# A change to a kernel

A Trainium2 kernel in raw Bass. Each change is traced through the code before it is run; then its result is given, and at the end why.

## The inputs

From the reference program:

~~~python
kernel_name = 'mk_seq_preln_d1_jaxref_r4_61c83c'
_drawn_inputs = setup_inputs
def setup_inputs(seed: int=0):
    np.random.seed(seed)
    _w = jnp.asarray
    def _L0_attn_setup():
        import jax, jax.numpy as jnp
        import numpy as np
        D_MODEL = 256
        N_HEADS = 16
        D_HEAD = D_MODEL // N_HEADS
        B, T = (2, 512)
        EPS = 1e-05
        key = jax.random.key(seed)
        ks = jax.random.split(key, 5)
        s = 1.0 / np.sqrt(D_MODEL)
        return {'x': jax.random.normal(ks[0], (B, T, D_MODEL), dtype=jnp.float32), 'W_q': jax.random.normal(ks[1], (D_MODEL, D_MODEL), dtype=jnp.float32) * s, 'W_k': jax.random.normal(ks[2], (D_MODEL, D_MODEL), dtype=jnp.float32) * s, 'W_v': jax.random.normal(ks[3], (D_MODEL, D_MODEL), dtype=jnp.float32) * s, 'W_o': jax.random.normal(ks[4], (D_MODEL, D_MODEL), dtype=jnp.float32) * s, 'gn_weight': jnp.ones((D_MODEL,), dtype=jnp.float32), 'gn_bias': jnp.zeros((D_MODEL,), dtype=jnp.float32)}
    _L0_attn_in = _L0_attn_setup()
    def _L0_ffn_setup():
        import jax, jax.numpy as jnp
        import numpy as np
        E = 8
        TOPK = 2
        PRIME = 11
        HASH_OFF = 7919
        N_SHARED = 1
        key = jax.random.key(seed)
        ks = jax.random.split(key, 8)
        B, T, C, Hs, Hr = (4, 2048, 256, 512, 256)
        sc = lambda k, shape, fan: jax.random.normal(k, shape, jnp.float32) * fan ** (-0.5)
        return {'x': jax.random.normal(ks[0], (B, T, C), jnp.float32), 't_emb': jax.random.normal(ks[1], (B, C), jnp.float32), 'sw1': sc(ks[2], (C, Hs), C), 'sb1': jnp.zeros((Hs,), jnp.float32), 'sw3': sc(ks[3], (C, Hs), C), 'sb3': jnp.zeros((Hs,), jnp.float32), 'sw2': sc(ks[4], (Hs, C), Hs), 'sb2': jnp.zeros((C,), jnp.float32), 'w1': sc(ks[5], (E, C, Hr), C), 'b1': jnp.zeros((E, Hr), jnp.float32), 'w2': sc(ks[6], (E, Hr, C), Hr), 'b2': jnp.zeros((E, C), jnp.float32)}
    _L0_ffn_in = _L0_ffn_setup()
    _d = {'L0_attn_x': _L0_attn_in['x'], 'L0_attn_W_q': _L0_attn_in['W_q'], 'L0_attn_W_k': _L0_attn_in['W_k'], 'L0_attn_W_v': _L0_attn_in['W_v'], 'L0_attn_W_o': _L0_attn_in['W_o'], 'L0_attn_gn_weight': _L0_attn_in['gn_weight'], 'L0_attn_gn_bias': _L0_attn_in['gn_bias'], 'L0_ffn_t_emb': _L0_ffn_in['t_emb'], 'L0_ffn_sw1': _L0_ffn_in['sw1'], 'L0_ffn_sb1': _L0_ffn_in['sb1'], 'L0_ffn_sw3': _L0_ffn_in['sw3'], 'L0_ffn_sb3': _L0_ffn_in['sb3'], 'L0_ffn_sw2': _L0_ffn_in['sw2'], 'L0_ffn_sb2': _L0_ffn_in['sb2'], 'L0_ffn_w1': _L0_ffn_in['w1'], 'L0_ffn_b1': _L0_ffn_in['b1'], 'L0_ffn_w2': _L0_ffn_in['w2'], 'L0_ffn_b2': _L0_ffn_in['b2']}
    _x0 = _d['L0_attn_x']
    _d['L0_attn_x'] = jax.random.normal(jax.random.fold_in(jax.random.key(seed), 1), (4, 1024, 256), dtype=_x0.dtype)
    del _x0
    return _d
def setup_inputs(seed=0):
    import zlib
    import numpy as np
    out = dict(_drawn_inputs(seed))
    spreads = {'L0_attn_gn_weight': (1.0, 0.2),
     'L0_attn_gn_bias': (0.0, 0.1),
     'L0_ffn_sb1': (0.0, 0.375),
     'L0_ffn_sb3': (0.0, 0.393),
     'L0_ffn_sb2': (0.0, 0.1),
     'L0_ffn_b1': (0.0, 0.503),
     'L0_ffn_b2': (0.0, 0.341)}
    factors = {}
    for name, (base, spread) in spreads.items():
        noise = np.random.default_rng([zlib.crc32(name.encode()), seed]).standard_normal(out[name].shape)
        drawn = base * np.exp(spread * noise) if base else spread * noise
        out[name] = jnp.asarray(drawn.astype(out[name].dtype))
    for name, factor in factors.items():
        out[name] = (out[name] * factor).astype(out[name].dtype)
    return out
~~~

## The kernel

This version passes the check below. Parts that the changes do not touch are left out, as marked.

~~~python
from contextlib import ExitStack
import concourse.bass as bass
from concourse import mybir
F32 = mybir.dt.float32
F32R = mybir.dt.float32r
ALU = mybir.AluOpType
ACT = mybir.ActivationFunctionType
P = 128
NBATCH, T, D = 4, 1024, 256
CB = D // P
NH, DH = 16, 16
EPS = 1e-5
SUPER = 256
NSUP = T // SUPER
TILES = SUPER // P
CH = 64
CPS = SUPER // CH
CPB = T // CH
GROUPS = NH * DH // P
PAIRS = 4
NE = 8
HS, HR = 512, 256
MS, MR = HS // P, HR // P
HALF = T // 2
ORDER = [NE - 1] + list(range(NE - 1))
MASK_COLS = dict(ident=(0, P), blockmask=(P, 2 * P), headmean=(2 * P, 3 * P), causal=(3 * P, 3 * P + CH),
                  parity=(3 * P + CH, 3 * P + CH + 2))
MASK_W = 3 * P + CH + 2
class SplitWeight:
    def __init__(self, nc, ctx, name, shape, lo_first=False):
        if not lo_first:
            self.hi = ctx.enter_context(nc.sbuf_tensor(name + "_hi", shape, F32R))
        with nc.sbuf_tensor(name + "_raw", shape, F32) as self.raw:
            pass
        self.lo = ctx.enter_context(nc.sbuf_tensor(name + "_lo", shape, F32R))
        if lo_first:
            self.hi = ctx.enter_context(nc.sbuf_tensor(name + "_hi", shape, F32R))
# ... lines 38 to 40 left out
def ahead(b, s, k):
    return b + (s + k) // NSUP, (s + k) % NSUP
def moe_retention(nc, xa, xs, wattn, gnw, gnb, sw1, sw3, sw2, w1, w2, sb1, sb3, b1, sb2, b2, decay, masks, out):
    x1_dram = nc.dram_tensor("x1_scratch", [NBATCH, P, NE * D], F32).ap()
    last = NBATCH - 1
    with ExitStack() as ctx:
        def sem(name):
            return ctx.enter_context(nc.semaphore(name))
        banks = [ctx.enter_context(nc.psum_tensor(f"bank{i}", [P, 512], F32)) for i in range(8)]
        p_bank, s_bank, y_bank = banks[0:2], banks[2], banks[3:5]
# ... lines 51 to 57 stand in the diff
        sw1_split = SplitWeight(nc, ctx, "sw1", [P, CB, HS])
        sw3_split = SplitWeight(nc, ctx, "sw3", [P, CB, HS])
        wo_split = SplitWeight(nc, ctx, "wo", [P, 1, CB, D])
        msk = sb("msk", [P, MASK_W])
# ... lines 62 to 85 left out
        with ExitStack() as phase1:
            def sb1_(name, shape, dt=F32):
                return sb(name, shape, dt, phase1)
            y0 = sb1_("y0", [P, GROUPS, SUPER])
            yT = sb1_("yT", [P, GROUPS, T])
            yn = sb1_("yn", [P, GROUPS, T])
            yhi = sb1_("yhi", [P, GROUPS, T], F32R)
            ylo = sb1_("ylo", [P, GROUPS, T], F32R)
            xin = [sb1_(f"xin{i}", [P, TILES, D]) for i in range(NSUP)]
            dec = sb1_("dec", [P, 2, GROUPS, T])
# ... lines 96 to 105 stand in the diff
                vtok[i] = sb1_(f"vtok{i}", [P, TILES, GROUPS, P])
                vexp[i] = sb1_(f"vexp{i}", [P, CPS, GROUPS * PAIRS, 32])
            pm = [sb1_(f"pm{i}", [P, 2 * PAIRS, CH]) for i in range(2)]
            state = [sb1_(f"state{i}", [P, GROUPS, P]) for i in range(2)]
        gf2 = sb("gf2", [P, HALF])
        ehi = [sb(f"ehi{i}", [P, MR, 2 * P], F32R) for i in range(4)]
        elo = [sb(f"elo{i}", [P, MR, 2 * P], F32R) for i in range(4)]
        ghi1 = sb("ghi1", [P, MS, HALF], F32R)
        glo1 = sb("glo1", [P, MS, HALF], F32R)
        xl = sb("xl", [P, NE, D])
        w1_split = SplitWeight(nc, ctx, "w1", [P, NE, CB, HR], lo_first=True)
        x2hi = sb("x2hi", [P, CB, T + P], F32R)
        x2lo = sb("x2lo", [P, CB, T + P], F32R)
        sw2_split = SplitWeight(nc, ctx, "sw2", [P, MS, D])
        w2_split = SplitWeight(nc, ctx, "w2", [P, NE, MR, D])
        ghi = [sb("ghi0", [P, MS, HALF], F32R), ghi1]
        glo = [sb("glo0", [P, MS, HALF], F32R), glo1]
        sil = [sb(f"sil{i}", [P, HALF]) for i in range(2)]
# ... lines 124 to 131 stand in the diff
        wo_hi, wo_lo = wo_split.hi[:, 0], wo_split.lo[:, 0]
        x_landed = [sem(f"x_landed{i}") for i in range(NSUP)]
        w_landed = [sem(f"w{n}_landed") for n in "qkvo"]
        dec0_landed, dec_landed, msk_landed, gn_landed = (sem(n) for n in ("dec0_landed", "dec_landed", "msk_landed", "gn_landed"))
        xres_landed, x1_stored = sem("xres_landed"), sem("x1_stored")
        whi_ready, wlo_ready, cleared, half_set = (sem(n) for n in ("whi_ready", "wlo_ready", "cleared", "half_set"))
        dve_passed, pool_passed = sem("dve_passed"), sem("pool_passed")
# ... lines 139 to 148 stand in the diff
            sem(n) for n in ("y_stats", "gn_aggr", "gn_mean", "gn_dev", "gn_sq", "gn_e", "gn_var"))
        gn_ve, gn_rstd, gn_a, gn_ma, gn_ready = (sem(n) for n in ("gn_ve", "gn_rstd", "gn_a", "gn_ma", "gn_ready"))
        yn_ready, yhi_ready, ylo_ready, o_done, x1_ready = (
            sem(n) for n in ("yn_ready", "yhi_ready", "ylo_ready", "o_done", "x1_ready"))
        w2_landed = sem("w2_landed")
        c2_landed, bias_landed, xl_landed, xr_landed, stored = (
            sem(n) for n in ("c2_landed", "bias_landed", "xl_landed", "xr_landed", "stored"))
        w1_landed, w1_hi, w1_lo = sem("w1_landed"), sem("w1_hi"), sem("w1_lo")
        sw2_landed, sw2_hi, w2_hi, w2_lo = sem("sw2_landed"), sem("sw2_hi"), sem("w2_hi"), sem("w2_lo")
        bias_ready, bias_part = sem("bias_ready"), sem("bias_part")
        ln2_stats, ln2_aggr, ln2_var, ln2_rstd, xn2_ready = (
            sem(n) for n in ("ln2_stats", "ln2_aggr", "ln2_var", "ln2_rstd", "xn2_ready"))
        t2_done, x2hi_ready, x2lo_ready = sem("t2_done"), sem("x2hi_ready"), sem("x2lo_ready")
        h1_done, h3_done, sil_ready, gf_ready, ghi_ready, glo_ready = (
            sem(n) for n in ("h1_done", "h3_done", "sil_ready", "gf_ready", "ghi_ready", "glo_ready"))
# ... lines 164 to 167 left out
        def _(sp):
# ... lines 169 to 228 left out
        def _(pe):
            def split_product(o, w, x, first=True, last=True):
                n = len(w)
                for c in range(n):
                    for j, (l, r) in enumerate(((0, 0), (1, 0), (0, 1))):
                        mm = nc.tensor.matmul(o, w[c][l], x[c][r], start=first and c == 0 and j == 0,
                                              stop=last and c == n - 1 and j == 2)
                return mm
            def transpose_x(b, s):
# ... lines 238 to 242 left out
                for c in range(CB):
                    for t in range(TILES):
                        mm = nc.tensor.transpose(bank[:, c * SUPER + t * P:c * SUPER + (t + 1) * P],
                                                 xin[s][:, t, c * P:(c + 1) * P], ident)
                mm.then_inc(t_done, 1)
            def project(b, s):
# ... lines 249 to 252 left out
                for i, (bank, done) in enumerate(((b_bank, q_done), (c_bank, k_done))):
# ... lines 254 to 261 left out
                    for g in range(GROUPS):
                        w = [(wqkv_split.hi[:, i, c, g * P:(g + 1) * P], wqkv_split.lo[:, i, c, g * P:(g + 1) * P]) for c in range(CB)]
                        mm = split_product(bank[:, g * SUPER:(g + 1) * SUPER], w, x)
# ... lines 265 to 269 left out
                for t in range(TILES):
                    w = [(xhi[:, c, t * P:(t + 1) * P], xlo[:, c, t * P:(t + 1) * P]) for c in range(CB)]
                    mm = split_product(a_bank[:, t * D:(t + 1) * D], w, [(wqkv_split.hi[:, 2, c, :], wqkv_split.lo[:, 2, c, :]) for c in range(CB)])
                mm.then_inc(v_done, 1)
            def k_by_tokens(b, s):
                h = b * NSUP + s
                pe.wait_ge(kT_ready, h + 1)
                pe.wait_ge(qT_ready, h + 1)
                for t in range(TILES):
                    for g in range(GROUPS):
                        o = (t * GROUPS + g) * P
                        mm = nc.tensor.transpose(b_bank[:, o:o + P], kT[s % 2][:, g, t * P:(t + 1) * P], ident)
                mm.then_inc(kt_done, 1)
            def scores(b, s, c):
# ... lines 284 to 295 stand in the diff
                m = s * CPS + c
                if not (isinstance(n, int) and n < 2):
                    pe.wait_ge(y_copied, n - 1)
# ... lines 299 to 307 left out
                for g in range(GROUPS):
                    for p in range(PAIRS):
                        mm = nc.tensor.matmul(y_bank[c % 2][32 * p:32 * p + 32, g * CH:(g + 1) * CH],
# ... lines 311 to 318 left out
                for g in range(GROUPS):
                    mm = nc.tensor.matmul(s_bank[:, g * P:(g + 1) * P], ktok[s % 2][lo:lo + CH, t, g, :],
# ... lines 321 to 323 left out
            def head_means(b):
                pe.wait_ge(kT_ready, (b + 1) * NSUP if isinstance(b, int) and b == last else b * NSUP + (NSUP + 2))
                pe.wait_ge(gn_aggr, b + 1)
                nc.tensor.matmul(c_bank[:, 0:GROUPS], headmean, y_mv[:, :, 0], start=True, stop=True).then_inc(gn_mean, 1)
# ... lines 328 to 330 left out
            def output(b, j, bank):
# ... lines 332 to 335 left out
                for i in range(2):
                    at = (2 * j + i) * P
                    w = [(yhi[:, c, at:at + P], ylo[:, c, at:at + P]) for c in range(CB)]
                    mm = split_product(bank[:, i * D:(i + 1) * D], w, [(wo_hi[:, c, :], wo_lo[:, c, :]) for c in range(CB)])
                mm.then_inc(o_done, 1)
            def step(b, s, norm=False, out=False):
                static = isinstance(b, int)
                g = b * NSUP + s
                more = [not (static and g + k >= NBATCH * NSUP) for k in range(3)]
                if more[1]:
                    project(*ahead(b, s, 1))
                for c in range(CPS):
                    if c == 0:
                        scores(b, s, 0)
                    if c + 1 < CPS:
# ... lines 351 to 380 stand in the diff
                    pe.wait_ge(x2lo_ready, b * 4 + 2)
                elif i == 1:
                    pe.wait_ge(x2lo_ready, b * 4 + 4)
                x = [(x2hi[:, c, half * HALF:(half + 1) * HALF], x2lo[:, c, half * HALF:(half + 1) * HALF]) for c in range(CB)]
                for w13, bank, done, read in ((sw1_split, h1_bank, h1_done, sil_ready), (sw3_split, h3_bank, h3_done, gf_ready)):
                    if i >= 2:
                        pe.wait_ge(read, b * 8 + (i - 1))
                    w = [(w13.hi[:, c, m * P:(m + 1) * P], w13.lo[:, c, m * P:(m + 1) * P]) for c in range(CB)]
                    split_product(bank[m % 2][:], w, x).then_inc(done, 1)
            def expert(b, q):
# ... lines 391 to 397 left out
                for m in range(MR):
                    w = [(w1_split.hi[:, e, c, m * P:(m + 1) * P], w1_split.lo[:, e, c, m * P:(m + 1) * P]) for c in range(CB)]
                    mm = split_product(e_bank[q % 4][:, m * 2 * P:(m + 1) * 2 * P], w, x)
                mm.then_inc(e_done, 1)
            def slot(b, s):
# ... lines 403 to 406 left out
                half, at = s // 4, slice(s % 4 * P, (s % 4 + 1) * P)
# ... lines 408 to 417 left out
                split_product(o_bank[s % 2][:, 0:D], g, w).then_inc(slot_done, 1)
            def experts(b, more):
                for q in range(3):
                    expert(b, q)
                for q in range(3, NE):
                    expert(b, q)
# ... lines 424 to 431 stand in the diff
            transpose_x(0, 0)
            transpose_x(0, 1)
            project(0, 0)
# ... lines 435 to 437 left out
            with pe.Fori(0, NBATCH - 1) as b:
                step(b, 2)
                step(b, 3)
                step(b + 1, 0, norm=True)
# ... lines 442 to 458 stand in the diff
            pe.wait_ge(w2_lo, 3)
            with pe.Fori(0, last) as b:
                experts(b, True)
                for i in range(2 * MS):
# ... lines 463 to 465 left out
        def _(act):
# ... lines 467 to 470 left out
            def copy_v(b, s):
# ... lines 472 to 476 left out
                for f in range(2):
                    for h2 in range(2):
                        last = nc.scalar.activation(dst[64 * h2:64 * h2 + 64, :, f, :, h2, :],
                                                    src[64 * f:64 * f + 64, :, :, h2, :], ACT.Copy)
                last.then_inc(v_copied, 1)
            def copy_k(b, s):
# ... lines 483 to 497 stand in the diff
                if s == 0 and c == 0 and not (isinstance(b, int) and b == 0):
                    act.wait_ge(y0_moved, b)
                dst = y0[:, :, c * CH:(c + 1) * CH] if s == 0 else yT[:, :, (s * CPS + c) * CH:(s * CPS + c + 1) * CH]
                nc.scalar.activation(dst,
                                     y_bank[c % 2][:, 0:GROUPS * CH].rearrange("p (g i) -> p g i", g=GROUPS),
                                     ACT.Copy).then_inc(y_copied, 1)
            def normalise_y(b):
                act.wait_ge(gn_ready, b + 1)
                act.wait_ge(y0_moved, b + 1)
                for g in range(GROUPS):
                    nc.scalar.activation(yn[:, g, :].rearrange("p (s k u) -> p s k u", s=NE, k=CPB),
                                         yT[:, g, :].rearrange("p (k s u) -> p s k u", s=NE, k=CPB),
                                         ACT.Identity, bias=y_b[:, g:g + 1], scale=y_a[:, g:g + 1]).then_inc(yn_ready, 1)
            def high_y(b, g):
                act.wait_ge(yn_ready, b * GROUPS + (g + 1))
                nc.scalar.activation(yhi[:, g, :], yn[:, g, :], ACT.Copy).then_inc(yhi_ready, 1)
            def step(b, s, norm=False, out=False):
                static = isinstance(b, int)
# ... lines 516 to 543 stand in the diff
                es = slice(part * NE // 2, (part + 1) * NE // 2)
                nc.scalar.activation(w1_split.hi[:, es], w1_split.raw[:, es], ACT.Copy).then_inc(w1_hi, 1)
            def high_w2(part):
                if part == 0:
# ... lines 548 to 561 stand in the diff
                if i >= 2:
                    act.wait_ge(gf_ready, b * 8 + (i - 1))
                nc.scalar.activation(sil[i % 2][:], h1_bank[i % 2][:], ACT.Silu, bias=s1b[:, m:m + 1]).then_inc(sil_ready, 1)
            def high_gate(b, i):
                act.wait_ge(gf_ready, b * 8 + (i + 1))
                nc.scalar.activation(ghi[i // MS][:, i % MS, :], gf[i % 3][:], ACT.Copy).then_inc(ghi_ready, 1)
            def experts(b, more):
                for q in range(NE):
# ... lines 570 to 578 left out
                    ge.then_inc(gelu_ready, 1)
                    act.wait_ge(gelu_ready, b * NE + (q + 1))
                    nc.scalar.activation(ehi[expert_buffer(e)][:], hf[q % 2][:], ACT.Copy).then_inc(ehi_ready, 1)
# ... lines 582 to 589 stand in the diff
                act.wait_ge(w_landed[i], 16)
                nc.scalar.activation(wqkv_split.hi[:, i], wqkv_split.raw[:, i], ACT.Copy).then_inc(whi_ready, 1)
                if i == 1:
                    high_x(0, 0)
# ... lines 594 to 602 stand in the diff
            act.wait_ge(sw13_landed, 32)
            for w in (sw1_split, sw3_split):
                nc.scalar.activation(w.hi[:], w.raw[:], ACT.Copy).then_inc(sw13_hi, 1)
            step(0, 1)
            with act.Fori(0, NBATCH - 1) as b:
                step(b, 2)
                step(b, 3)
                step(b + 1, 0, norm=True)
# ... lines 611 to 633 stand in the diff
            act.wait_ge(x1_stored, NBATCH * 16)
            with act.Fori(0, last) as b:
                experts(b, True)
                for i in range(2 * MS):
# ... lines 638 to 642 left out
        def _(dve):
            def passed(s, value):
                dve.wait_ge(s, value)
                dve.sem_inc(dve_passed, 1)
# ... lines 647 to 658 left out
            def ln_apply(b, s):
                h = b * NSUP + s
                dve.wait_ge(ln_rstd, h + 1)
                for t in range(TILES):
# ... lines 663 to 676 stand in the diff
                nc.vector.tensor_tensor(xlo[:].rearrange("p c t -> p (c t)"), t_bank(h)[:],
                                        xhi[:].rearrange("p c t -> p (c t)").bitcast(F32), ALU.subtract).then_inc(xlo_ready, 1)
            def decay_qk(b, s, i):
# ... lines 680 to 682 left out
                nc.vector.tensor_tensor(dst[s % 2][:], bank[:].rearrange("p (g t) -> p g t", g=GROUPS),
                                        dec[:, i, :, s * SUPER:(s + 1) * SUPER], ALU.mult).then_inc(ready, 1)
# ... lines 685 to 706 left out
            def gn_spread(b):
                dve.wait_ge(gn_mean, b + 1)
                nc.vector.tensor_copy(y_mh[:], c_bank[:, 0:GROUPS])
                nc.vector.tensor_tensor(y_d[:], c_bank[:, 0:GROUPS], y_mv[:, :, 0], ALU.subtract).then_inc(gn_dev, 1)
                dve.wait_ge(gn_dev, b + 1)
                nc.vector.tensor_tensor(y_dd[:], y_d[:], y_d[:], ALU.mult).then_inc(gn_sq, 1)
                dve.wait_ge(gn_sq, b + 1)
                nc.vector.tensor_tensor(y_e[:], y_dd[:], y_mv[:, :, 1], ALU.add).then_inc(gn_e, 1)
            def gn_eps(b):
                dve.wait_ge(gn_var, b + 1)
                nc.vector.tensor_scalar(y_ve[:], c_bank[:, 8:8 + GROUPS], EPS, None, ALU.add).then_inc(gn_ve, 1)
            def gn_affine(b):
                dve.wait_ge(gn_rstd, b + 1)
                nc.vector.tensor_tensor(y_a[:], y_r[:], gn_w[:], ALU.mult).then_inc(gn_a, 1)
                dve.wait_ge(gn_a, b + 1)
                nc.vector.tensor_tensor(y_ma[:], y_mh[:], y_a[:], ALU.mult).then_inc(gn_ma, 1)
                dve.wait_ge(gn_ma, b + 1)
                nc.vector.tensor_tensor(y_b[:], gn_b[:], y_ma[:], ALU.subtract).then_inc(gn_ready, 1)
            def low_y(b, g):
                dve.wait_ge(yhi_ready, b * GROUPS + (g + 1))
                nc.vector.tensor_tensor(ylo[:, g, :], yn[:, g, :], yhi[:, g, :].bitcast(F32), ALU.subtract).then_inc(ylo_ready, 1)
            def residual(b, j, bank):
                if j == 0:
                    dve.wait_ge(xres_landed, (b + 1) * 16)
                dve.wait_ge(o_done, b * 4 + (j + 1))
                part = xres[:, 2 * j:2 * j + 2, :].rearrange("p s d -> p (s d)")
                nc.vector.tensor_tensor(part, bank[:], part, ALU.add).then_inc(x1_ready, 1)
            def step(b, s, norm=False, out=False):
                static = isinstance(b, int)
                g = b * NSUP + s
                more = [not (static and g + k >= NBATCH * NSUP) for k in range(3)]
# ... lines 738 to 741 left out
                if more[2]:
                    ln_sums(*ahead(b, s, 2))
                if more[1]:
                    decay_qk(*ahead(b, s, 1), 0)
# ... lines 746 to 793 stand in the diff
                for t in range(4):
                    bs = nc.vector.bn_stats(ln2_st[:, t, :], xl[:, 4 * half + t, :])
                bs.then_inc(ln2_stats, 1)
                passed(ln2_stats, b * 2 + (half + 1))
# ... lines 798 to 800 left out
                dve.wait_ge(ln2_aggr, b * 2 + (half + 1))
                nc.vector.tensor_scalar(ln2_ve[:], ln2_mv[:, :, 1], EPS, None, ALU.add).then_inc(ln2_var, 1)
            def ln2_apply(b, half):
                dve.wait_ge(ln2_rstd, b * 2 + (half + 1))
                for t in range(4):
# ... lines 806 to 821 stand in the diff
                    dve.wait_ge(glo_ready, b * 8 + (i - 2))
                dve.wait_ge(h3_done, b * 8 + (i + 1))
                dve.wait_ge(sil_ready, b * 8 + (i + 1))
                nc.vector.scalar_tensor_tensor(gf[i % 3][:], h3_bank[i % 2][:], s3b[:, m:m + 1], sil[i % 2][:],
                                               ALU.add, ALU.mult).then_inc(gf_ready, 1)
            def low_gate(b, i):
                half, m = i // MS, i % MS
# ... lines 829 to 840 left out
            def experts(b, more):
# ... lines 842 to 844 left out
                for q in range(2, NE):
                    if more and q in (2, 4):
                        ln2_sums(b + 1, q // 2 - 1)
                    low_expert(b, q)
                    if more and q in (2, 4):
# ... lines 850 to 857 stand in the diff
                dve.wait_ge(*hi_done)
                nc.vector.scalar_tensor_tensor(w.flat(w.lo, first, end), w.flat(w.raw, first, end), scale,
                                               w.flat(w.hi, first, end).bitcast(F32), ALU.mult, ALU.subtract).then_inc(w2_lo, 1)
            for i in range(2):
                nc.vector.memset(vexp[i][:], 0.0).then_inc(cleared, 1)
# ... lines 863 to 865 left out
            def low_w(i):
# ... lines 867 to 869 left out
                nc.vector.tensor_tensor(lo, raw, hi.bitcast(F32), ALU.subtract).then_inc(wlo_ready, 1)
# ... lines 871 to 874 left out
            low_w(2)
            dve.wait_ge(msk_landed, 16)
            dve.wait_ge(dec0_landed, 16)
# ... lines 878 to 885 stand in the diff
            step(0, 0)
            step(0, 1)
            with dve.Fori(0, NBATCH - 1) as b:
                step(b, 2)
                step(b, 3)
                step(b + 1, 0, norm=True)
                step(b + 1, 1, out=True)
            step(NBATCH - 1, 2)
            step(NBATCH - 1, 3)
# ... lines 895 to 905 stand in the diff
            low_y(last, 1)
            low_gate(0, 1)
# ... lines 908 to 920 stand in the diff
                low_gate(0, i - 1)
            with dve.Fori(0, last) as b:
                experts(b, True)
                for i in range(2 * MS):
# ... lines 925 to 929 left out
        def _(pool):
            def passed(s, value):
                pool.wait_ge(s, value)
                pool.sem_inc(pool_passed, 1)
# ... lines 934 to 939 left out
            def move_y0(b):
                if not (isinstance(b, int) and b == 0):
# ... lines 942 to 952 stand in the diff
                    move_y0(b)
            def ln2_power(b, half):
                pool.wait_ge(ln2_var, b * 2 + (half + 1))
# ... lines 956 to 974 left out
            def slot_bias_means():
                passed(bias_part, NE + 1)
                nc.gpsimd.tensor_scalar(slot_bias[:], slot_bias[:], 0.25, None, ALU.mult).then_inc(bias_part, 1)
                pool.wait_ge(bias_part, NE + 2)
                nc.gpsimd.tensor_tensor(slot_bias[:], slot_bias[:], sbias[:].unsqueeze(1).broadcast_to([P, NE, D]),
# ... lines 980 to 989 stand in the diff
                low_w(w, sw13_hi, i + 1, 0, CB, sw13_lo)
            with pool.Fori(0, NBATCH - 1) as b:
# ... lines 992 to 1009 left out
def constants():
# ... lines 1011 to 1022 left out
    masks[:, slice(*MASK_COLS["causal"])] = np.tile(time[None, :] >= time[:, None], (2, 1))
# ... lines 1024 to 1063 left out
~~~

## The check

Each version is built for the chip and then run in the instruction-level simulator with its race detector on. The run must end, and the outputs must be finite and agree with the reference within bounds. A version can fail by a data race, a semaphore race, a deadlock, NaN or inf, wrong values, a read of memory that it has not written, or a refusal by the build. The simulator fills memory that was never written with NaN and refuses most reads of bytes that still belong to an earlier tile.

## Change 1, to the kernel above

~~~diff
--- before.py
+++ after.py
@@ -51,7 +51,6 @@
         a_bank, b_bank, c_bank = banks[5:8]
         last_out_bank = (c_bank, y_bank[0], y_bank[1], s_bank)
         h1_bank, h3_bank = (a_bank, p_bank[0]), (b_bank, p_bank[1])
-        t2_bank = (a_bank, b_bank, p_bank[0], p_bank[1])
         e_bank, o_bank = (*y_bank, a_bank, b_bank), (s_bank, c_bank)
         def sb(name, shape, dt=F32, stack=ctx):
             return stack.enter_context(nc.sbuf_tensor(name, shape, dt))
@@ -96,10 +95,12 @@
             wqkv_split = SplitWeight(nc, phase1, "wqkv", [P, 3, CB, D])
             xhi = sb1_("xhi", [P, CB, SUPER], F32R)
             xlo = sb1_("xlo", [P, CB, SUPER], F32R)
-            qexp, keo, qT, kT, ktok, vtok, vexp = ([None, None] for _ in range(7))
+            qexp_hi, qexp_lo, keo_hi, keo_lo, qT, kT, ktok, vtok, vexp = ([None, None] for _ in range(9))
             for i in range(2):
-                qexp[i] = sb1_(f"qexp{i}", [P, CPS, GROUPS, PAIRS, CH])
-                keo[i] = sb1_(f"keo{i}", [P, CPS, GROUPS, 2, CH])
+                qexp_hi[i] = sb1_(f"qexp_hi{i}", [P, CPS, GROUPS, PAIRS, CH], F32R)
+                qexp_lo[i] = sb1_(f"qexp_lo{i}", [P, CPS, GROUPS, PAIRS, CH], F32R)
+                keo_hi[i] = sb1_(f"keo_hi{i}", [P, CPS, GROUPS, 2, CH], F32R)
+                keo_lo[i] = sb1_(f"keo_lo{i}", [P, CPS, GROUPS, 2, CH], F32R)
                 qT[i] = sb1_(f"qT{i}", [P, GROUPS, SUPER])
                 kT[i] = sb1_(f"kT{i}", [P, GROUPS, SUPER])
                 ktok[i] = sb1_(f"ktok{i}", [P, TILES, GROUPS, P])
@@ -124,8 +125,14 @@
         gf = [sb("gf0", [P, HALF]), sb("gf1", [P, HALF]), gf2]
         def const(name):
             return msk[:, slice(*MASK_COLS[name])]
+        def by_chunks(a):
+            return a[:].rearrange("p g (c j) -> p c g j", c=CPS)
         def t_bank(h):
             return p_bank[0] if isinstance(h, int) and h == 1 else a_bank
+        def t2_bank(b, j):
+            if isinstance(b, int) and b == 0:
+                return (a_bank, b_bank, c_bank, c_bank)[j]
+            return (a_bank, b_bank, p_bank[0], p_bank[1])[j]
         def expert_buffer(e):
             return 3 if e == NE - 1 else e % 3
         ident, blockmask, headmean, causal, parity = (const(n) for n in ("ident", "blockmask", "headmean", "causal", "parity"))
@@ -139,10 +146,10 @@
         ln_stats, ln_aggr, ln_var, ln_rstd, xn_ready = (sem(n) for n in ("ln_stats", "ln_aggr", "ln_var", "ln_rstd", "xn_ready"))
         t_done, xhi_ready, xlo_ready = sem("t_done"), sem("xhi_ready"), sem("xlo_ready")
         q_done, k_done, v_done, kt_done = (sem(n) for n in ("q_done", "k_done", "v_done", "kt_done"))
-        keo_ready, y0_moved = sem("keo_ready"), sem("y0_moved")
+        keo_hi_ready, keo_ready, y0_moved = sem("keo_hi_ready"), sem("keo_ready"), sem("y0_moved")
         sw13_landed, sw13_hi, sw13_lo = sem("sw13_landed"), sem("sw13_hi"), sem("sw13_lo")
-        qT_ready, kT_ready, v_copied, ktok_copied, qexp_ready = (
-            sem(n) for n in ("qT_ready", "kT_ready", "v_copied", "ktok_copied", "qexp_ready"))
+        qT_ready, kT_ready, v_copied, ktok_copied, qexp_hi_ready, qexp_lo_ready = (
+            sem(n) for n in ("qT_ready", "kT_ready", "v_copied", "ktok_copied", "qexp_hi_ready", "qexp_lo_ready"))
         sc_done, pm_ready, y_done, y_copied, s_done, s_ready = (
             sem(n) for n in ("sc_done", "pm_ready", "y_done", "y_copied", "s_done", "s_ready"))
         y_stats, gn_aggr, gn_mean, gn_dev, gn_sq, gn_e, gn_var = (
@@ -284,12 +291,13 @@
                 n = (b * NSUP + s) * CPS + c
                 if c == 0:
                     pe.wait_ge(keo_ready, b * NSUP + (s + 1))
-                    pe.wait_ge(qexp_ready, b * NSUP + (s + 1))
+                    pe.wait_ge(qexp_lo_ready, (b * NSUP + (s + 1)) * PAIRS)
                 if not (isinstance(n, int) and n < 2):
                     pe.wait_ge(pm_ready, n - 1)
                 for g in range(GROUPS):
-                    mm = nc.tensor.matmul(p_bank[c % 2][:, g * PAIRS * CH:(g + 1) * PAIRS * CH],
-                                          keo[s % 2][:, c, g, :, :], qexp[s % 2][:, c, g, :, :], start=True, stop=True)
+                    mm = split_product(p_bank[c % 2][:, g * PAIRS * CH:(g + 1) * PAIRS * CH],
+                                       [(keo_hi[s % 2][:, c, g, :, :], keo_lo[s % 2][:, c, g, :, :])],
+                                       [(qexp_hi[s % 2][:, c, g, :, :], qexp_lo[s % 2][:, c, g, :, :])])
                 mm.then_inc(sc_done, 1)
             def retain(b, s, c):
                 n = (b * NSUP + s) * CPS + c
@@ -351,30 +359,41 @@
                         scores(b, s, c + 1)
                     elif more[1]:
                         k_by_tokens(*ahead(b, s, 1))
-                    if out and c == CPS - 1:
+                    if out and c >= 2:
                         output(b - 1, c, c_bank)
                     retain(b, s, c)
                     if c == 0 and more[2]:
                         transpose_x(*ahead(b, s, 2))
-                    if c == 0 and not more[1]:
-                        transpose_x2(0, 0)
+                    if norm and c == 0:
+                        head_means(b - 1)
                     if norm and c == 1:
-                        head_means(b - 1)
-                    if norm and c == 2:
                         head_vars(b - 1)
-                    if out and c < CPS - 1:
+                    if out and c < 2:
                         output(b - 1, c, c_bank)
+                    if not more[1]:
+                        if c == 0:
+                            for j in range(3):
+                                transpose_x2(0, j)
+                        if c == 2:
+                            transpose_x2(0, 3)
+                            pe.wait_ge(c2_landed, 48)
+                            pe.wait_ge(sw13_lo, 2)
+                            shared(0, 0)
                 if out:
                     pe.wait_ge(x1_ready, b * 4)
-            def transpose_x2(b, half):
-                if not (isinstance(b, int) and b == 0) and half == 0:
+            def transpose_x2(b, j):
+                half, c = j // CB, j % CB
+                if isinstance(b, int) and b == 0:
+                    if j == 3:
+                        pe.wait_ge(x2lo_ready, 3)
+                elif j == 0:
                     pe.wait_ge(gelu_ready, b * NE)
-                pe.wait_ge(xn2_ready, b * 2 + (half + 1))
-                for c in range(CB):
-                    for t in range(4):
-                        mm = nc.tensor.transpose(t2_bank[2 * half + c][:, t * P:(t + 1) * P],
-                                                 xl[:, 4 * half + t, c * P:(c + 1) * P], ident)
-                    mm.then_inc(t2_done, 1)
+                if c == 0:
+                    pe.wait_ge(xn2_ready, b * 2 + (half + 1))
+                for t in range(4):
+                    mm = nc.tensor.transpose(t2_bank(b, j)[:, t * P:(t + 1) * P],
+                                             xl[:, 4 * half + t, c * P:(c + 1) * P], ident)
+                mm.then_inc(t2_done, 1)
             def shared(b, i):
                 half, m = i // MS, i % MS
                 if i == 0:
@@ -424,8 +443,8 @@
                     slot(b, q - 3)
                 slot(b, NE - 3)
                 if more:
-                    transpose_x2(b + 1, 0)
-                    transpose_x2(b + 1, 1)
+                    for j in range(4):
+                        transpose_x2(b + 1, j)
                 slot(b, NE - 2)
                 slot(b, NE - 1)
             pe.wait_ge(msk_landed, 16)
@@ -442,17 +461,15 @@
                 step(b + 1, 1, out=True)
             step(NBATCH - 1, 2)
             step(NBATCH - 1, 3)
-            transpose_x2(0, 1)
+            pe.wait_ge(x2lo_ready, 4)
             head_means(last)
-            pe.wait_ge(c2_landed, 48)
-            pe.wait_ge(sw13_lo, 2)
-            shared(0, 0)
+            shared(0, 1)
             head_vars(last)
-            for i in range(1, MS):
+            for i in range(2, MS + 1):
                 shared(0, i)
             for j in range(4):
                 output(last, j, last_out_bank[j])
-            for i in range(MS, 2 * MS):
+            for i in range(MS + 1, 2 * MS):
                 shared(0, i)
             pe.wait_ge(x1_ready, NBATCH * 4)
             pe.wait_ge(w1_lo, 4)
@@ -483,15 +500,14 @@
                 h = b * NSUP + s
                 act.wait_ge(kt_done, h + 1)
                 nc.scalar.activation(ktok[s % 2][:].rearrange("p t g n -> p (t g n)"), b_bank[:], ACT.Copy).then_inc(ktok_copied, 1)
-            def spread_q(b, s, pairs):
-                h = b * NSUP + s
-                if 0 in pairs:
-                    act.wait_ge(qT_ready, h + 1)
-                for p in pairs:
+            def spread_q(b, s):
+                h = b * NSUP + s
+                act.wait_ge(qT_ready, h + 1)
+                for p in range(PAIRS):
                     at = slice(32 * p, 32 * p + 32)
-                    cp = nc.scalar.activation(qexp[s % 2][at, :, :, p, :], qT[s % 2][at].rearrange("p g (c i) -> p c g i", c=CPS), ACT.Copy)
-                if PAIRS - 1 in pairs:
-                    cp.then_inc(qexp_ready, 1)
+                    cp = nc.scalar.activation(qexp_hi[s % 2][at, :, :, p, :], qT[s % 2][at].rearrange("p g (c i) -> p c g i", c=CPS),
+                                              ACT.Copy)
+                cp.then_inc(qexp_hi_ready, 1)
             def copy_y(b, s, c):
                 n = (b * NSUP + s) * CPS + c
                 act.wait_ge(y_done, n + 1)
@@ -516,28 +532,32 @@
                 g = b * NSUP + s
                 more = [not (static and g + k >= NBATCH * NSUP) for k in range(3)]
                 if more[1]:
+                    spread_q(*ahead(b, s, 1))
                     copy_v(*ahead(b, s, 1))
                 copy_y(b, s, 0)
                 if more[2]:
                     high_x(*ahead(b, s, 2))
                 if not more[1]:
+                    high_x2(0, 0)
+                    high_x2(0, 1)
                     high_w1(0)
-                    high_x2(0, 0)
-                if more[1]:
-                    spread_q(*ahead(b, s, 1), (0, 1))
                 copy_y(b, s, 1)
-                if more[1]:
-                    spread_q(*ahead(b, s, 1), (2, 3))
+                if not more[1]:
+                    high_x2(0, 2)
                 copy_y(b, s, 2)
+                if norm:
+                    normalise_y(b - 1)
                 if more[1]:
                     copy_k(*ahead(b, s, 1))
                 else:
-                    high_w1(1)
+                    high_x2(0, 3)
+                    silu(0, 0)
                 copy_y(b, s, 3)
                 if norm:
-                    normalise_y(b - 1)
                     for g in range(GROUPS):
                         high_y(b - 1, g)
+                if not more[1]:
+                    high_w1(1)
             def high_w1(part):
                 if part == 0:
                     act.wait_ge(w1_landed, 16)
@@ -548,14 +568,13 @@
                     act.wait_ge(w2_landed, 16)
                 es = slice(part * NE // 2, (part + 1) * NE // 2)
                 nc.scalar.activation(w2_split.hi[:, es], w2_split.raw[:, es], ACT.Copy, scale=0.25).then_inc(w2_hi, 1)
-            def high_x2(b, half):
-                for c in range(CB):
-                    j = 2 * half + c
-                    act.wait_ge(t2_done, b * 4 + (j + 1))
-                    cp = nc.scalar.activation(x2hi[:, c, half * HALF:(half + 1) * HALF], t2_bank[j][:], ACT.Copy)
-                    if half == 0:
-                        cp = nc.scalar.activation(x2hi[:, c, T:T + P], t2_bank[j][:, 0:P], ACT.Copy)
-                    cp.then_inc(x2hi_ready, 1)
+            def high_x2(b, j):
+                half, c = j // CB, j % CB
+                act.wait_ge(t2_done, b * 4 + (j + 1))
+                cp = nc.scalar.activation(x2hi[:, c, half * HALF:(half + 1) * HALF], t2_bank(b, j)[:], ACT.Copy)
+                if half == 0:
+                    cp = nc.scalar.activation(x2hi[:, c, T:T + P], t2_bank(b, j)[:, 0:P], ACT.Copy)
+                cp.then_inc(x2hi_ready, 1)
             def silu(b, i):
                 m = i % MS
                 act.wait_ge(h1_done, b * 8 + (i + 1))
@@ -582,8 +601,8 @@
                     if q == 1:
                         high_gate(b, 2 * MS - 1)
                 if more:
-                    high_x2(b + 1, 0)
-                    high_x2(b + 1, 1)
+                    for j in range(4):
+                        high_x2(b + 1, j)
             for i in range(3):
                 act.dma_start(wqkv_split.raw[:, i], wattn[:, i]).then_inc(w_landed[i], 16)
             for i in range(3):
@@ -594,9 +613,9 @@
             act.wait_ge(v_done, 1)
             high_x(0, 1)
             copy_k(0, 0)
-            act.wait_ge(cleared, 4)
+            act.wait_ge(cleared, 6)
             copy_v(0, 0)
-            spread_q(0, 0, range(PAIRS))
+            spread_q(0, 0)
             act.wait_ge(w_landed[3], 16)
             nc.scalar.activation(wo_hi, wo_split.raw[:, 0], ACT.Copy).then_inc(whi_ready, 1)
             step(0, 0)
@@ -611,23 +630,21 @@
                 step(b + 1, 1, out=True)
             step(NBATCH - 1, 2)
             step(NBATCH - 1, 3)
-            high_x2(0, 1)
-            silu(0, 0)
+            silu(0, 1)
             normalise_y(last)
-            silu(0, 1)
+            silu(0, 2)
             high_gate(0, 0)
             high_y(last, 0)
-            silu(0, 2)
+            silu(0, 3)
             high_y(last, 1)
             high_gate(0, 1)
-            silu(0, 3)
+            silu(0, 4)
             high_gate(0, 2)
             high_gate(0, 3)
             act.wait_ge(sw2_landed, 16)
             nc.scalar.activation(sw2_split.hi[:], sw2_split.raw[:], ACT.Copy, scale=0.5).then_inc(sw2_hi, 1)
             high_w2(0)
             high_w2(1)
-            silu(0, 4)
             for i in range(5, 8):
                 silu(0, i)
                 high_gate(0, i - 1)
@@ -663,14 +680,20 @@
                     ts = nc.vector.tensor_scalar(xin[s][:, t, :], xin[s][:, t, :], ln_mv[:, t, 0:1], ln_r[:, t:t + 1],
                                                  ALU.subtract, ALU.mult)
                 ts.then_inc(xn_ready, 1)
-            def spread_k(b, s, odd):
-                h = b * NSUP + s
-                if odd == 0:
-                    dve.wait_ge(kT_ready, h + 1)
-                k = kT[s % 2][:].rearrange("p g (c j) -> p c g j", c=CPS)
-                ts = nc.vector.tensor_scalar(keo[s % 2][:, :, :, odd, :], k, parity[:, odd:odd + 1], None, ALU.mult)
-                if odd:
-                    ts.then_inc(keo_ready, 1)
+            def spread_k_hi(b, s):
+                h = b * NSUP + s
+                dve.wait_ge(kT_ready, h + 1)
+                for odd in range(2):
+                    ts = nc.vector.tensor_scalar(keo_hi[s % 2][:, :, :, odd, :], by_chunks(kT[s % 2]), parity[:, odd:odd + 1], None, ALU.mult)
+                ts.then_inc(keo_hi_ready, 1)
+            def spread_k_lo(b, s):
+                dve.wait_ge(keo_hi_ready, b * NSUP + (s + 1))
+                for odd in range(2):
+                    for g in range(GROUPS):
+                        tt = nc.vector.scalar_tensor_tensor(keo_lo[s % 2][:, :, g, odd, :], by_chunks(kT[s % 2])[:, :, g, :],
+                                                            parity[:, odd:odd + 1], keo_hi[s % 2][:, :, g, odd, :].bitcast(F32),
+                                                            ALU.mult, ALU.subtract)
+                tt.then_inc(keo_ready, 1)
             def low_x(b, s):
                 h = b * NSUP + s
                 dve.wait_ge(xhi_ready, h + 1)
@@ -746,48 +769,52 @@
                     decay_qk(*ahead(b, s, 1), 1)
                 if more[2]:
                     ln_apply(*ahead(b, s, 2))
-                if out:
-                    for g in range(GROUPS):
-                        low_y(b - 1, g)
                 mask_scores(b, s, 0)
                 if more[1]:
-                    spread_k(*ahead(b, s, 1), 0)
+                    spread_k_hi(*ahead(b, s, 1))
                 mask_scores(b, s, 1)
                 mask_state(b, s, 0)
                 early = more[1] and not more[2]
                 if more[2]:
                     low_x(*ahead(b, s, 2))
+                if norm:
+                    gn_spread(b - 1)
+                if out:
+                    residual(b - 1, 0, c_bank)
                 if early:
                     ln2_sums(0, 0)
                 if not more[1]:
                     low_x2(0, 0)
-                if out:
-                    residual(b - 1, 0, c_bank)
+                    low_x2(0, 1)
                 mask_scores(b, s, 2)
                 mask_state(b, s, 1)
                 if norm:
-                    gn_spread(b - 1)
+                    gn_eps(b - 1)
                 if out:
                     residual(b - 1, 1, c_bank)
-                if more[1]:
-                    spread_k(*ahead(b, s, 1), 1)
                 if early:
                     ln2_apply(0, 0)
+                if not more[1]:
+                    low_x2(0, 2)
+                if more[1]:
+                    spread_k_lo(*ahead(b, s, 1))
                 mask_scores(b, s, 3)
+                if norm:
+                    gn_affine(b - 1)
+                if out:
+                    residual(b - 1, 2, c_bank)
                 mask_state(b, s, 2)
                 if early:
                     ln2_sums(0, 1)
-                if norm:
-                    gn_eps(b - 1)
-                if out:
-                    residual(b - 1, 2, c_bank)
-                if norm:
-                    gn_affine(b - 1)
+                if not more[1]:
+                    low_x2(0, 3)
                 if out:
                     residual(b - 1, 3, c_bank)
                 mask_state(b, s, 3)
                 if early:
                     ln2_apply(0, 1)
+                if not more[1]:
+                    gate(0, 0)
             def ln2_sums(b, half):
                 if half == 0:
                     dve.wait_ge(xl_landed, (b + 1) * 16)
@@ -806,16 +833,15 @@
                     ts = nc.vector.tensor_scalar(xl[:, 4 * half + t, :], xl[:, 4 * half + t, :], ln2_mv[:, t, 0:1], ln2_r[:, t:t + 1],
                                                  ALU.subtract, ALU.mult)
                 ts.then_inc(xn2_ready, 1)
-            def low_x2(b, half):
-                for c in range(CB):
-                    j = 2 * half + c
-                    dve.wait_ge(x2hi_ready, b * 4 + (j + 1))
-                    at = slice(half * HALF, (half + 1) * HALF)
-                    tt = nc.vector.tensor_tensor(x2lo[:, c, at], t2_bank[j][:], x2hi[:, c, at].bitcast(F32), ALU.subtract)
-                    if half == 0:
-                        tt = nc.vector.tensor_tensor(x2lo[:, c, T:T + P], t2_bank[j][:, 0:P], x2hi[:, c, T:T + P].bitcast(F32),
-                                                     ALU.subtract)
-                    tt.then_inc(x2lo_ready, 1)
+            def low_x2(b, j):
+                half, c = j // CB, j % CB
+                dve.wait_ge(x2hi_ready, b * 4 + (j + 1))
+                at = slice(half * HALF, (half + 1) * HALF)
+                tt = nc.vector.tensor_tensor(x2lo[:, c, at], t2_bank(b, j)[:], x2hi[:, c, at].bitcast(F32), ALU.subtract)
+                if half == 0:
+                    tt = nc.vector.tensor_tensor(x2lo[:, c, T:T + P], t2_bank(b, j)[:, 0:P], x2hi[:, c, T:T + P].bitcast(F32),
+                                                 ALU.subtract)
+                tt.then_inc(x2lo_ready, 1)
             def gate(b, i):
                 m = i % MS
                 if i >= 3:
@@ -850,8 +876,8 @@
                         ln2_apply(b + 1, q // 2 - 1)
                     add_slot(b, q - 2)
                 if more:
-                    low_x2(b + 1, 0)
-                    low_x2(b + 1, 1)
+                    for j in range(4):
+                        low_x2(b + 1, j)
                 add_slot(b, NE - 2)
                 add_slot(b, NE - 1)
             def low_w2(w, hi_done, scale, first, end):
@@ -878,8 +904,8 @@
             decay_qk(0, 0, 0)
             decay_qk(0, 0, 1)
             low_x(0, 1)
-            spread_k(0, 0, 0)
-            spread_k(0, 0, 1)
+            spread_k_hi(0, 0)
+            spread_k_lo(0, 0)
             low_w(3)
             dve.wait_ge(gn_landed, 32)
             dve.wait_ge(dec_landed, 16)
@@ -895,11 +921,9 @@
             y_sums(last, NSUP - 1)
             gn_channels(last)
             gn_spread(last)
-            low_x2(0, 1)
+            gate(0, 1)
             gn_eps(last)
-            gate(0, 0)
             gn_affine(last)
-            gate(0, 1)
             low_gate(0, 0)
             low_y(last, 0)
             gate(0, 2)
@@ -908,13 +932,13 @@
             gate(0, 3)
             low_gate(0, 2)
             low_gate(0, 3)
+            gate(0, 4)
             low_w2(sw2_split, (sw2_hi, 1), 0.5, 0, MS)
             residual(last, 0, last_out_bank[0])
             residual(last, 1, last_out_bank[1])
             low_w2(w2_split, (w2_hi, 1), 0.25, 0, NE // 2)
             residual(last, 2, last_out_bank[2])
             residual(last, 3, last_out_bank[3])
-            gate(0, 4)
             low_w2(w2_split, (w2_hi, 2), 0.25, NE // 2, NE)
             for i in range(5, 8):
                 gate(0, i)
@@ -942,11 +966,30 @@
                     passed(yn_ready, b * GROUPS)
                 passed(y_copied, b * CPB + CPS)
                 nc.gpsimd.tensor_copy(yT[:, :, 0:SUPER], y0[:]).then_inc(y0_moved, 1)
+            def low_y(b, g):
+                passed(yhi_ready, b * GROUPS + (g + 1))
+                nc.gpsimd.tensor_tensor(ylo[:, g, :], yn[:, g, :], yhi[:, g, :].bitcast(F32), ALU.subtract).then_inc(ylo_ready, 1)
+            def spread_q_low(b, s):
+                h = b * NSUP + s
+                passed(qexp_hi_ready, h + 1)
+                for p in range(PAIRS):
+                    if p:
+                        pool.wait_ge(qexp_lo_ready, h * PAIRS + p)
+                    at = slice(32 * p, 32 * p + 32)
+                    nc.gpsimd.tensor_tensor(qexp_lo[s % 2][at, :, :, p, :], by_chunks(qT[s % 2])[at],
+                                            qexp_hi[s % 2][at, :, :, p, :].bitcast(F32), ALU.subtract).then_inc(qexp_lo_ready, 1)
+                passed(qexp_lo_ready, (h + 1) * PAIRS)
             def step(b, s, norm=False, out=False):
                 static = isinstance(b, int)
                 g = b * NSUP + s
+                if out:
+                    low_y(b - 1, 0)
                 if not (static and g + 2 >= NBATCH * NSUP):
                     ln_power(*ahead(b, s, 2))
+                if out:
+                    low_y(b - 1, 1)
+                if not (static and g + 1 >= NBATCH * NSUP):
+                    spread_q_low(*ahead(b, s, 1))
                 if norm:
                     gn_power(b - 1)
                 if s == 1:
@@ -980,10 +1023,14 @@
                                         ALU.add).then_inc(bias_ready, 1)
             nc.gpsimd.memset(minus_half[:], -0.5).then_inc(half_set, 1)
             pool.wait_ge(half_set, 1)
+            def clear_q(i):
+                for q in (qexp_hi[i], qexp_lo[i]):
+                    nc.gpsimd.memset(q[:].bitcast(F32), 0.0).then_inc(cleared, 1)
+            clear_q(0)
             ln_power(0, 0)
             ln_power(0, 1)
-            for i in range(2):
-                nc.gpsimd.memset(qexp[i][:], 0.0).then_inc(cleared, 1)
+            clear_q(1)
+            spread_q_low(0, 0)
             step(0, 0)
             step(0, 1)
             for i, w in enumerate((sw1_split, sw3_split)):
~~~

### Trace

1. The hunks, in diff order.
- Banks: `t2_bank` becomes a function. For static b=0 it returns a, b, c, c; otherwise the old four banks.
- Phase-1 SBUF: `qexp` and `keo` become hi/lo pairs, two buffers each.
- Semaphores: `keo_hi_ready`, `qexp_hi_ready` and `qexp_lo_ready` are new, and `qexp_ready` goes.
- PE: `scores` becomes a three-term split product. `output`, `head_means`, `head_vars` and `transpose_x2` move. `shared(0, 0)` moves inside the last step, after chunk 2's `retain`.
- ACT: `spread_q` writes hi only. `normalise_y` moves earlier. `high_x2` is per j, and `silu(0, 0)` moves into the last step before `copy_y(b, s, 3)`.
- DVE: `spread_k_hi/lo` are new, and the gn, residual and `low_x2` calls are reordered. `gate(0, 0)` goes to the end of the last step.
- Pool: `low_y`, `spread_q_low` and `clear_q` are added. The `cleared` target goes from 4 to 6.

2. Counts. `cleared` receives 2 from the `vexp` memsets and 2+2 from `clear_q(0)` and `clear_q(1)`, so 6 agrees with `act.wait_ge(cleared, 6)`. `qexp_lo_ready` receives 4 per step. For h=0 the PE wait is (0+1)*4 = 4, and for h=15 it is 64. Pool's inner waits are h*4+p for p=1..3, which match its own preceding increments. `keo_ready` still receives one increment per step, from `tt` in `spread_k_lo`.

3. First writers of the new operands. Off-diagonal parts of `qexp_hi` and `qexp_lo` are zeroed by `clear_q`, and ACT waits for 6 before `spread_q(0, 0)`. Pool's lo writes follow its own memsets, through `qexp_hi_ready`, which ACT raises only after `cleared` 6. Both `keo` halves are written fully for odd 0 and 1. No Pool operand is in PSUM: `qT`, `qexp` and `ylo` are all SBUF. That closes.

4. The norm step's order, with the question of a deadlock. ACT's `normalise_y` stands before `copy_y(3)` and needs `gn_ready`. DVE raises it in `gn_affine`, after `mask_scores(3)`. That needs PE's `scores(3)`, issued in trip c=2 before `retain(2)`. PE's `retain(3)` waits `y_copied` at n-1, which chunk 1's copy meets. Pool reaches `gn_power` after `spread_q_low`, whose hi part ACT writes first in the step. No cycle shows in the printed lines.

5. The out step. `output(b-1, 2)` is issued before `retain(2)`. DVE's `residual 2` stands before `mask_state(2)`, and `residual 1` after `mask_state(1)`, which depends on `retain(1)`. These run forward only. Pool's `low_y` waits `yhi_ready`, which ACT raised in the step before. Closed, apart from waits inside `output`, whose first lines are left out.

6. SBUF overlays. `phase1` is an inner ExitStack, so buffers allocated after it start again at its base. Sizes are per partition, in KiB from that base.
- Phase 1: y0 0–2, yT 2–10, yn 10–18, yhi 18–26, ylo 26–34, xin 34–42, dec 42–58, wqkv 58–70 (raw shares lo), xhi/xlo 70–74.
- Set 0: qexp_hi 74–82, qexp_lo 82–90, keo_hi 90–94, keo_lo 94–98, qT 98–100, kT 100–102, ktok 102–104, vtok 104–106, vexp 106–110.
- Set 1: the same 36 KiB, 110–146. Then pm0 146–148, pm1 148–150, state0/1 150–152.
- Phase 2: gf2 0–2, ehi 2–10, elo 10–18, ghi1 18–26, glo1 26–34, xl 34–42, w1 42–74, x2hi 74–83, x2lo 83–92, sw2 92–100, w2 100–132, ghi0 132–140, glo0 140–148, sil0 148–150, sil1 150–152, gf0/1 152–156.

Before the change phase 1 ended at 128, so `sil` lay above all of it. Now it ends at 152, and sil0 has exactly the bytes of `pm[1]`. Growth in peak space is absorbed by phase 2, which already reached 156.

7. x2hi/x2lo over set 0. In `step(3, 3)` s%2 is 1, so set 0 is idle on PE. x2hi is written after `t2_done`, from transposes PE issues after the previous step's scores and `scores(3,3,0..1)`. qexp_lo0 and keo_hi0, under x2lo, were read by those earlier PE matmuls. PE matmuls complete in program order, as the Trainium skill's TensorE page says, so the `t2_done` to `x2hi_ready` chain covers both.

8. sil0 over pm1, last step, by hand. PE in trip c=2: `scores(3)`, `retain(2)`, `transpose_x2(0, 3)` with wait `x2lo_ready` 3, then `shared(0, 0)`, whose first half raises `h1_done` to 1. Trip c=3 then runs `retain(3)`, which multiplies by the masked scores of chunk 3. The mask and retain bodies are left out, but the two-deep `pm`, beside `p_bank[c % 2]` and the wait `pm_ready, n - 1`, puts chunk 3 in `pm[1]`.

ACT: `silu(0, 0)` waits only `h1_done` 1 (i=0, so there is no `gf_ready` wait) and writes all 512 words of `sil[0]`. It stands before `copy_y(3)`, so no `y_done` of chunk 3 has been awaited.

DVE: `low_x2(0, 2)` raises `x2lo_ready` to 3, then `mask_scores(3)` writes pm1. PE's wait of 3 does not include that write.

Does something order `silu`'s write after `retain(3)`'s read? `retain(3)` follows `shared(0, 0)` on PE, and `h1_done` fires before the h3 half has even run. Nothing orders them, nor `silu`'s write against `mask_scores(3)`'s write. In fact the natural schedule has `silu` overwrite pm1 while, or before, PE reads it.

9. A second meeting of the same kind: `silu(0, 1)` writes sil1, the bytes of both `state` buffers. PE's `shared(0, 1)` waits `x2lo_ready` 4, raised before DVE's `mask_state(3)`. If that body writes `state` in the last step, this is unordered too; its lines are left out.

10. PSUM in the last step. j=3 reuses c_bank only after `x2lo_ready` 3, so DVE has read j=2. `shared(0, 0)` into a_bank and b_bank needs x2lo j=0 and j=1 done, which wait 3 includes. `head_means(last)` on c_bank follows wait 4. `gate(0, 0)` writes gf0 at 152, beyond phase 1.

11. Forecast. Counts, operands, banks and the reordered chains hold as far as printed. The enlarged phase 1 slides `pm[1]` under `sil[0]`, while `silu(0, 0)` was moved into the step that still uses `pm[1]`. Those accesses are unordered on every schedule, so the race detector should report a data race first; wrong values would follow behind it.

Verdict before the run: it fails with a data race (chance of passing: 7 in 100).

### Result

The version failed with a data race.

~~~text
RaceCondition: Single-core race (core 0)
WRITE(sil0) without proper synchronization with prior op READ(pm1) which is PE instruction #2011, but this WRITE is only synchronized with PE instructions through #2002.
Prior Instruction I-1541 :  PE Matmult wait:S[pm_ready]>=64 out=[dt.float32@bank4_set:[[512, 32], [1, 64]]] in=[dt.float32@pm1_set:[[512, 128], [1, 64]], dt.float32@vexp1_set+768:[[1024, 128], [1, 32]]] start_tensor_calc=False stop_tensor_calc=True tile_size=(128, 32) tile_position=(0, 0) 
Current Instruction I-2799 : ACT Activation wait:S[h1_done]>=1 out=[dt.float32@sil0_set:[[512, 128], [1, 512]]] in=[dt.float32@bank5_set:[[512, 128], [1, 512]], dt.float32@s1b_set:[[4, 128], [1, 1]], 1, 0] func=ActivationFunctionType.Silu  update:S[sil_ready]++1
~~~

## Trying a fix

Step 8 found this fault: `silu(0, 0)`, I-2799, writes `sil0` over `pm1`, which `retain` still reads in I-1541; its `h1_done` wait covers PE only through #2002, not #2011. Step 9's `sil[1]`/`state` overlap is mended too, by giving both places to `qT[1]` and `kT[1]`, unused by then.

~~~diff
--- before.py
+++ after.py
@@ -102,6 +102,7 @@
                 keo_hi[i] = sb1_(f"keo_hi{i}", [P, CPS, GROUPS, 2, CH], F32R)
                 keo_lo[i] = sb1_(f"keo_lo{i}", [P, CPS, GROUPS, 2, CH], F32R)
-                qT[i] = sb1_(f"qT{i}", [P, GROUPS, SUPER])
-                kT[i] = sb1_(f"kT{i}", [P, GROUPS, SUPER])
+                if i == 0:
+                    qT[i] = sb1_(f"qT{i}", [P, GROUPS, SUPER])
+                    kT[i] = sb1_(f"kT{i}", [P, GROUPS, SUPER])
                 ktok[i] = sb1_(f"ktok{i}", [P, TILES, GROUPS, P])
                 vtok[i] = sb1_(f"vtok{i}", [P, TILES, GROUPS, P])
@@ -109,4 +110,6 @@
             pm = [sb1_(f"pm{i}", [P, 2 * PAIRS, CH]) for i in range(2)]
             state = [sb1_(f"state{i}", [P, GROUPS, P]) for i in range(2)]
+            qT[1] = sb1_("qT1", [P, GROUPS, SUPER])
+            kT[1] = sb1_("kT1", [P, GROUPS, SUPER])
         gf2 = sb("gf2", [P, HALF])
         ehi = [sb(f"ehi{i}", [P, MR, 2 * P], F32R) for i in range(4)]
~~~

`sil[0]` and `sil[1]` now cover `qT[1]` and `kT[1]`, whose uses precede `scores(3, 3)` and hence `h1_done`. `pm` and `state` move under `glo[0]`, at 142–148 KiB, written only after `gate(0, 1)` has waited for PE past `retain`. Phase 1 still ends at 152 KiB, and places below 134 stay put. No count changes. Left-out waits, or another race hidden behind this one, remain the risk. Chance of passing: 80 in 100.

The patched version failed with a data race.

~~~text
RaceCondition: Single-core race (core 0)
WRITE(sil0) without proper synchronization with prior op READ(qT1) which is PE instruction #2009, but this WRITE is only synchronized with PE instructions through #2002.
Prior Instruction I-1538 :  PE Matmult wait:S[s_ready]>=60 out=[dt.float32@bank4_set:[[512, 128], [1, 64]]] in=[dt.float32@qT1_set+192:[[512, 128], [1, 64]], dt.float32@state0_set:[[256, 128], [1, 128]]] start_tensor_calc=True stop_tensor_calc=False tile_size=(128, 128) tile_position=(0, 0) 
Current Instruction I-2799 : ACT Activation wait:S[h1_done]>=1 out=[dt.float32@sil0_set:[[512, 128], [1, 512]]] in=[dt.float32@bank5_set:[[512, 128], [1, 512]], dt.float32@s1b_set:[[4, 128], [1, 1]], 1, 0] func=ActivationFunctionType.Silu  update:S[sil_ready]++1
~~~

### A second try, on top of the first

The run shows the first race gone, but the patch fell short: it took `qT[1]` for dead by the last step. I-1538, PE #2009, reads `qT1` beside `state0`, and offset 192 is chunk 3 of group 0, so it likely belongs to a left-out line of `retain`. `qT[1]` came first after `state`, at 148–150 KiB, where I-2799 writes `sil0`. That write's wait for `h1_done` 1 reaches only #2002, since `shared(0, 0)` precedes `retain(b, s, 3)`. `sil0` needs a place whose last PE use precedes `shared(0, 0)`. The printed PE read of `kT[1]` is `k_by_tokens`, issued in `step(3, 2)`; its spreads end before `scores(3, 3, 0)`. So the two are exchanged. `sil1`, then over `qT[1]`, waits for `h1_done` 2 from `shared(0, 1)`, issued after that `retain`.

~~~diff
--- before.py
+++ after.py
@@ -110,6 +110,6 @@
             pm = [sb1_(f"pm{i}", [P, 2 * PAIRS, CH]) for i in range(2)]
             state = [sb1_(f"state{i}", [P, GROUPS, P]) for i in range(2)]
+            kT[1] = sb1_("kT1", [P, GROUPS, SUPER])
             qT[1] = sb1_("qT1", [P, GROUPS, SUPER])
-            kT[1] = sb1_("kT1", [P, GROUPS, SUPER])
         gf2 = sb("gf2", [P, HALF])
         ehi = [sb(f"ehi{i}", [P, MR, 2 * P], F32R) for i in range(4)]
~~~

`sil0` then covers `kT[1]`, whose DVE readers end with `keo_ready` 16, which PE awaits before `scores(3, 3, 0)`. `sil1` covers `qT[1]`, whose last PE reader precedes `shared(0, 1)`. Both buffers have the same size, so no other address and no count moves. A left-out late reader of `kT[1]`, or a further race at `ghi[0]`, `glo[0]` or the second-phase weights, could still fail the run. Chance of passing: 82 in 100.

The patched version passed the check.

The pass confirms that `sil0` over `kT[1]` and `sil1` over `qT[1]` is clean in the simulator; the patched version was not run on a chip. It cures the fault by placement, adds no wait and gives up none of the change. The first try's "unused by then", and "whose uses precede `scores(3, 3)`", guessed at left-out lines and are false for `qT[1]`: PE #2009 reads it. No run tested the `sil1` move alone.

## Why change 1 failed

Placement and order protected these bytes before the change. Phase 1 ended at 128 KiB, below `sil`, and `silu(0, 0)` stood after the last step, so after `copy_y(b, s, 3)`; PE's `shared(0, 0)`, for whose `h1_done` it waits, stood after the last step too. The change took both away.

The deciding rule is from the Trainium skill's "Trainium Architecture — The Big Picture": engines run in parallel and are ordered only by semaphores. A chip could read SiLU values as scores, so it is exposed too (not run).

The second race falls under the same rule: bytes are free only after their last use on every engine, and `qT[1]` keeps a PE reader after `shared(0, 0)`.

The trace in hindsight. Step 8 decided it, on step 6's addresses; the first message confirms both, including chunk 3 in `pm[1]`, which step 8 inferred because the mask and retain bodies are left out.

Step 9 draws a conclusion that its premises do not carry: the sentence "PE's `shared(0, 1)` waits `x2lo_ready` 4, raised before DVE's `mask_state(3)`" is true but leaves out `head_means(last)`, issued on PE before `shared(0, 1)`. It waits `gn_aggr` >= 4, which likely comes from `gn_channels(last)`, after DVE's last `mask_state(3)`. So "unordered too" does not follow; that increment is not printed. The patched version has `sil1` at 150–152 KiB over `qT[1]`, off `state`, so its pass does not settle whether that overlap was a race.

The pass of the patched version leaves steps 2 to 5, 7 and 10 without a reported fault in the simulator.

To carry over. When a change resizes a phase whose SBUF bytes later buffers reuse, or moves later-phase work into that phase, recompute the addresses. For each later-phase write, check that it is ordered after the last read and the last write of the bytes now under it; across engines that order must come from a chain of semaphore waits.
